# A change to a kernel

A Trainium2 kernel in Tile for eight cores. Each change is traced through the code before it is run; then its result is given, and at the end why.

## The inputs

From the reference program:

~~~python
kernel_name = 'mk_decoder_postln_d1_seqx_r8_5c6ec9'
~~~

The reference program's inputs, by name, type and shape, before any split over the cores:

~~~text
x: bfloat16 [16, 64, 256]
ctx_1024: bfloat16 [16, 64, 128]
L0_attn_Wq: bfloat16 [256, 256]
L0_attn_Wk: bfloat16 [256, 256]
L0_attn_Wv: bfloat16 [256, 256]
L0_attn_Wo: bfloat16 [256, 256]
L0_attn_Wbeta: bfloat16 [256, 16]
L0_attn_ln_w: bfloat16 [16, 16]
L0_attn_ln_b: bfloat16 [16, 16]
L0_attn_Wg1: bfloat16 [256, 16]
L0_attn_Wg2: bfloat16 [16, 256]
L0_attn_norm_w: bfloat16 [256]
L0_xattn_Wq: bfloat16 [256, 2048]
L0_xattn_Wk: bfloat16 [128, 2048]
L0_xattn_Wv: bfloat16 [128, 2048]
L0_xattn_Wo: bfloat16 [2048, 256]
L0_xattn_gq: bfloat16 [128]
L0_xattn_gk: bfloat16 [128]
L0_ffn_w_gate_up: bfloat16 [1408, 256]
L0_ffn_w_down: bfloat16 [256, 704]
~~~

## The kernel

This version passes the check below. Parts that the changes do not touch are left out, as marked.

~~~python
from contextlib import ExitStack, contextmanager
import numpy as np
import ml_dtypes
from concourse import mybir
import concourse.bass as bass
F32 = mybir.dt.float32
BF = mybir.dt.bfloat16
AF = mybir.ActivationFunctionType
OP = mybir.AluOpType
AX = mybir.AxisListType
ENG = mybir.EngineType
MAGIC = 12582912.0
# ... lines 13 to 20 left out
def bc(ap, shape):
    return ap.to_broadcast(shape)
def kernel(tc, ins, outs):
    nc = tc.nc
    V, S, G, T = nc.vector, nc.scalar, nc.gpsimd, nc.tensor
    out = outs[0]
    idx = np.arange(128)
    p16 = idx % 16
    same = (idx[:, None] // 16) == (idx[None, :] // 16)
    trim = np.ones((128, 64), np.float32)
    trim[:, 0:16] = p16[:, None] <= np.arange(16)[None, :]
    cen = (p16[:, None] == np.arange(16)[None, :]) - 1.0 / 16
    selg = np.zeros((128, 128), np.float32)
    selg[idx // 16, idx] = 1.0
    onec = np.zeros((128, 79), np.float32)
    onec[:, [15, 47]] = 1.0
    sel2 = (idx[:, None] % 32) == np.arange(16)[None, :]
    table = np.concatenate([np.eye(128), same, trim, cen, selg, onec, sel2], axis=1).astype(ml_dtypes.bfloat16)
    ctab = nc.inline_tensor(table, name="ctab")
    etab = nc.inline_tensor(np.eye(128).astype(np.float32), name="etab")
    with tc.tile_pool(name="w", bufs=1) as W, tc.tile_pool(name="ps", bufs=1, space=bass.MemoryType.PSUM) as P:
        def sb(shape, dt=F32, name=None):
            return W.tile(shape, dt, name=name)
        _n = [0]
        def ps(dt=F32, n=512, parts=128, tag="g"):
            _n[0] += 1
            return P.tile([parts, n], dt, name=f"{tag}{_n[0]}", tag=tag, bufs={"g": 4, "x": 2}[tag])
        kp = lambda nm: ins[nm][:, :].rearrange("(k p) n -> p k n", p=128)
        hb = lambda nm: ins[nm][:, :].rearrange("(h g) e -> (g e) h", h=2)
        x_sb = sb([128, 256], BF, "x_sb")
        nc.sync.dma_start(out=x_sb[:], in_=ins["x"][:, :, :].rearrange("b t f -> (b t) f"))
        ct = sb([128, 559], BF, "ct")
        nc.scalar.dma_start(out=ct[:], in_=ctab[:, :])
        ident, bdmask, trimask, cenm = ct[:, 0:128], ct[:, 128:256], ct[:, 256:320], ct[:, 320:336]
        selg, onec, sel2 = ct[0:8, 336:464], ct[:, 464:543], ct[0:64, 543:559]
        wk = sb([128, 2, 256], BF, "wk")
        nc.sync.dma_start(out=wk[:], in_=kp("L0_attn_Wk"))
        wbeta = sb([128, 2, 16], BF, "wbeta")
        nc.scalar.dma_start(out=wbeta[:], in_=kp("L0_attn_Wbeta"))
# ... lines 60 to 67 stand in the diff
        w2 = sb([32, 704], BF, "w2")
        nc.sync.dma_start(out=w2[:], in_=ins["L0_ffn_w_down"][:, :])
        wq = sb([128, 2, 256], BF, "wq")
# ... lines 71 to 76 stand in the diff
        nc.gpsimd.dma_start(out=wg2[:], in_=ins["L0_attn_Wg2"][:, :])
        ctx_sb = sb([128, 128], BF, "ctx_sb")
        nc.sync.dma_start(out=ctx_sb[:], in_=ins["ctx_1024"][:, :, :].rearrange("b t f -> (b t) f"))
        xwk = sb([128, 2048], BF, "xwk")
        nc.sync.dma_start(out=xwk[:], in_=ins["L0_xattn_Wk"][:, :])
        gq = sb([128, 1], BF, "gq")
        nc.gpsimd.dma_start(out=gq[:], in_=ins["L0_xattn_gq"][:].rearrange("(p o) -> p o", o=1))
        gk = sb([128, 1], BF, "gk")
        nc.gpsimd.dma_start(out=gk[:], in_=ins["L0_xattn_gk"][:].rearrange("(p o) -> p o", o=1))
        nw = sb([128, 2], BF, "nw")
        nc.gpsimd.dma_start(out=nw[:], in_=ins["L0_attn_norm_w"][:].rearrange("(j r) -> r j", j=2))
# ... lines 88 to 90 left out
        nc.sync.dma_start(out=xwv[:], in_=ins["L0_xattn_Wv"][:, :])
# ... lines 92 to 94 left out
        nc.sync.dma_start(out=xwo[:], in_=ins["L0_xattn_Wo"][:, :].rearrange("(h p) n -> p h n", p=128))
        eyef = sb([128, 128], F32, "eyef")
        nc.sync.dma_start(out=eyef[:], in_=etab[:, :])
        def const(val, nm, dt=F32):
            t = sb([128, 1], dt, nm)
            G.memset(t[:], val)
            return t
        eps6 = const(1e-6, "eps6")
        eps5 = const(1e-5, "eps5")
        ones = const(1.0, "ones", BF)
        nmag = const(-MAGIC, "nmag")
        nl128 = const(-float(np.log(128.0)), "nl128")
        ln2 = const(float(np.log(2.0)), "ln2")
        def rsqrt(outap, inap, scale, eps, tmp):
            S.activation(tmp, inap, AF.Ln, bias=eps, scale=scale)
            return S.activation(outap, tmp, AF.Exp, scale=-0.5)
        def sigmoid(outap, inap, clampt, bias=0.0):
            V.tensor_scalar(clampt, inap, -1.0, 40.0, OP.mult, OP.min)
            S.activation(clampt, clampt, AF.Exp)
            S.activation(clampt, clampt, AF.Ln, bias=1.0)
            return S.activation(outap, clampt, AF.Exp, scale=-1.0, bias=bias)
        H2 = lambda ap, fh: ap.rearrange("p (c f x) -> p c f x", c=4, f=2)[:, :, fh, :]
        C = lambda t, c: t[:, 64 * c:64 * c + 64]
        fe = lambda ap: ap.rearrange("p (f e) -> p f e", f=4)
        b16 = lambda ap: bc(ap.unsqueeze(2), [128, 4, 16])
        bd = lambda nm, cs: {c: sb([128, 4, 128], BF, f"{nm}{c}") for c in cs}
        t0b, keb, knb, vb = bd("t0b", range(4)), bd("keb", range(4)), bd("knb", (1, 2, 3)), bd("vb", range(4))
        v4 = [sb([128, 64], BF, f"v{c}") for c in range(4)]
        aq = [sb([128, 4, 4 - c, 16], BF, f"aq{c}") for c in range(4)]
        ch = {c: sb([128, 3, 64], F32, f"ch{c}") for c in (1, 2, 3)}
        akk = {(a, c): sb([128, 4, 128], BF, f"akk{a}{c}") for c in (1, 2, 3) for a in range(c)}
        M = {}
        def proj(p, off, lhs):
            for fh in range(2):
                for k in range(2):
                    T.matmul(H2(p[:, off:off + 256], fh), lhs(k, fh), xT[:, k, :], start=k == 0, stop=k == 1)
        def expand(eng, dst, src):
            return eng.tensor_tensor(out=dst[:].rearrange("p f (g d) -> p f g d", g=8),
                                     in0=bc(src.rearrange("p (f d) -> p f d", f=4).unsqueeze(2), [128, 4, 8, 16]),
# ... lines 134 to 156 stand in the diff
            pav = pa[:, 0:64 * n].rearrange("p (f x) -> p f x", f=4)
            for f in range(4):
                T.matmul(pav[:, f, :], keb[c][:, f, :], qTn[:].rearrange("p (c f t) -> p c f t", c=4, f=4)[:, c:4, f, :], start=True, stop=True)
            return lambda: V.tensor_tensor(out=aq[c][:].rearrange("p f c t -> p f (c t)"), in0=pav,
                                           in1=bc(trimask[:, 0:16 * n].unsqueeze(1), [128, 4, 16 * n]), op=OP.mult)
        def mm_o(c):
            for f in range(4):
                fs = slice(16 * f, 16 * f + 16)
                if c < 3:
# ... lines 166 to 175 stand in the diff
            V.tensor_reduce(out=s1[:], in_=fe(pb[:, 0, :]), op=OP.add, axis=AX.X)
            lt = sb([128, 4], F32, f"lt{c}")
            rR = sb([128, 2, 4], F32, f"rR{c}")
            S.activation(lt[:], s1[:], AF.Ln, bias=eps6[:], scale=1.0 / 16)
            S.activation(rR[:, 1, :], lt[:], AF.Exp, scale=-1.0)
            M["s", c] = S.activation(rR[:, 0, :], lt[:], AF.Exp, scale=-0.5)
            act()
            V.tensor_tensor(out=pb[:, 3, :], in0=pb[:, 0, :], in1=ch[c][:, 0, :], op=OP.mult)
            s3 = sb([128, 3, 4], F32, f"s3{c}")
            V.tensor_reduce(out=s3[:].rearrange("p k f -> p (k f)"), in_=pb[:, 1:4, :].rearrange("p k (f e) -> p (k f) e", f=4),
                            op=OP.add, axis=AX.X)
            V.scalar_tensor_tensor(out=fe(ch[c][:, 2, :]), in0=b16(s3[:, 0, :]), scalar=-1.0 / 16, in1=fe(pb[:, 1, :]), op0=OP.mult, op1=OP.add)
            hide()
            wt = sb([128, 2, 4], F32, f"wt{c}")
            wz = sb([128, 4], F32, f"wz{c}")
            pz = sb([128, 2, 64], F32, f"pz{c}")
            V.scalar_tensor_tensor(out=wt[:], in0=s3[:, 1:3, :], scalar=1.0 / 16, in1=rR[:], op0=OP.mult, op1=OP.mult)
            V.tensor_tensor(out=pz[:].rearrange("p k (f e) -> p k f e", f=4), in0=ch[c][:, 1:3, :].rearrange("p k (f e) -> p k f e", f=4),
                            in1=bc(rR[:].unsqueeze(3), [128, 2, 4, 16]), op=OP.mult)
# ... lines 195 to 201 stand in the diff
        tr = sb([128, 4, 256], F32, "tr")
        ogT = sb([128, 2, 2, 4, 16], BF, "ogT")
        def post(lo, hi):
            n = hi - lo
            cs = slice(64 * lo, 64 * hi)
            pQf = (pQ if lo == 0 else pQ3)[:, 0:n, :].rearrange("p c x -> p (c x)")
            ov = lambda t: t.rearrange("p (c f t) -> p c f t", c=n, f=4)
            S.activation(sqb[:, 0, cs], pQf, AF.Square)
            pr = ps()
            T.matmul(pr[:, 0:64 * n], bdmask, sqb[:, 0, cs], start=True, stop=True)
            yield
            V.tensor_tensor(out=og[:, cs], in0=pQf, in1=wsig[:, cs], op=OP.mult)
            yield
            rsqrt(tr[:, 1, cs], pr[:, 0:64 * n], 1.0 / 16, eps6[:], tr[:, 0, cs])
            yield
            V.tensor_tensor(out=og[:, cs], in0=og[:, cs], in1=tr[:, 1, cs], op=OP.mult)
            V.tensor_tensor(out=og[:, cs], in0=og[:, cs], in1=qbs[:, cs], op=OP.add)
            yield
            S.activation(sqb[:, 1, cs], og[:, cs], AF.Square)
            pr = ps()
            T.matmul(pr[:, 0:64 * n], bdmask, sqb[:, 1, cs], start=True, stop=True)
            yield
            rsqrt(tr[:, 3, cs], pr[:, 0:64 * n], 1.0 / 16, eps6[:], tr[:, 2, cs])
            yield
            V.tensor_tensor(out=ogT[:, :, :, lo:hi, :].rearrange("p f b c t -> p c (f b) t"), in0=ov(og[:, cs]), in1=ov(tr[:, 3, cs]), op=OP.mult)
            yield
        cT = sb([128, 128], BF, "cT")
        gqk = sb([128, 1], F32, "gqk")
        kTr = sb([128, 16, 128], BF, "kTr")
        xsq = sb([128, 16, 128], BF, "xsq")
        kTx = sb([128, 16, 128], BF, "kTx")
        vN = sb([128, 2, 8, 128], BF, "vN")
        hs = lambda t, g: t[:, 4 * g:4 * g + 4, :].rearrange("p h x -> p (h x)")
        def mm_k(g):
            pk = ps(tag="x")
            for i in range(4):
                h = 4 * g + i
# ... lines 239 to 245 stand in the diff
        def mm_kb(g):
            pk = ps(tag="x")
            for i in range(4):
                T.matmul(pk[:, 128 * i:128 * i + 128], bc(sel2[:, 4 * g + i:4 * g + i + 1], [64, 128]), xrh[:], start=True, stop=True)
# ... lines 250 to 256 stand in the diff
            return lambda: S.copy(vN[:, b, 4 * q:4 * q + 4, :].rearrange("p h d -> p (h d)"), pv[:])
        am1, am2 = sb([88, 2], F32, "am1"), sb([32, 1], F32, "am2")
        sc1, sc2 = sb([88, 2], F32, "sc1"), sb([32, 1], F32, "sc2")
        iv1, iv2 = sb([88, 2], F32, "iv1"), sb([32, 1], F32, "iv2")
        qq1, qq2 = sb([88, 2, 256], F32, "qq1"), sb([32, 704], F32, "qq2")
        w1q, w2q = sb([88, 2, 256], BF, "w1q"), sb([32, 704], BF, "w2q")
        pay = sb([128, 550], BF, "pay")
# ... lines 264 to 267 left out
        xc = sb([128, 256], F32, "xc")
        xst = sb([128, 6], F32, "xst")
        xmv = sb([128, 2], F32, "xmv")
        with tc.manual_schedule(engines={ENG.PE, ENG.Activation, ENG.DVE, ENG.Pool}):
            xT = sb([128, 2, 128], BF, "xT")
            pt = ps(BF, 1024)
            pt2 = ps(BF, 1024)
            for k, (p, cp) in enumerate(((pt, V.tensor_copy), (pt2, S.copy))):
                T.transpose(p[:, 0:128], x_sb[:, 128 * k:128 * k + 128], ident)
                cp(xT[:, k, :].rearrange("p (c b t) -> p b c t", c=4, b=2), p[:, 0:128].rearrange("p (b c t) -> p b c t", b=2, c=4))
            wbr = sb([128, 2, 256], BF, "wbr")
            V.tensor_copy(wbr[:].rearrange("p k (h e) -> p (k h) e", e=16), bc(wbeta[:].rearrange("p k h -> p (k h)").unsqueeze(2), [128, 32, 16]))
            pK, pV, pQB = ps(), ps(), ps()
            proj(pK, 0, lambda k, fh: wk[:, k, 128 * fh:128 * fh + 128])
            proj(pQB, 256, lambda k, fh: wbr[:, k, 128 * fh:128 * fh + 128])
            ksq = sb([128, 256], BF, "ksq")
            S.activation(ksq[:], pK[:, 0:256], AF.Square)
            V.tensor_reduce(out=am1[:], in_=w1[:], op=OP.max, axis=AX.X, apply_absolute_value=True)
            beta = sb([128, 256], F32, "beta")
            clamp(beta[:], pQB[:, 256:512])
            pks = ps(tag="x")
            T.matmul(pks[:, 0:256], bdmask, ksq[:], start=True, stop=True)
            pw2n = ps(tag="x")
            T.matmul(pw2n[:, 0:32], selg, lnn[:].rearrange("p h e -> p (h e)"), start=True, stop=True)
            proj(pQB, 0, lambda k, fh: wq[:, k, 128 * fh:128 * fh + 128])
            proj(pV, 0, lambda k, fh: wv[:, k, 128 * fh:128 * fh + 128])
            pg1 = ps(tag="x")
            for k in range(2):
                T.matmul(pg1[0:16, 0:128], wg1[:, k, :], xT[:, k, :], start=k == 0, stop=k == 1)
# ... lines 297 to 323 stand in the diff
            cenw = sb([128, 2, 2, 16], BF, "cenw")
            lbd = sb([128, 2, 128], BF, "lbd")
            for fh in range(2):
                G.tensor_scalar(cenf[:, fh, :], cenm, lnf[:, 0, fh:fh + 1], 0.0, OP.mult, OP.add)
# ... lines 328 to 482 stand in the diff
            tq = sb([128, 16], F32, "tq")
            rq = sb([128, 16], F32, "rq")
            def mm_xq(g):
                pq = ps()
                for i in range(4):
# ... lines 488 to 496 stand in the diff
            pT = sb([128, 8, 128], BF, "pT")
            oT = sb([128, 16, 128], BF, "oT")
            sm = sb([128, 16, 64], F32, "sm")
            ex = sb([128, 16, 64], F32, "ex")
            mx = sb([128, 16], F32, "mx")
            nb = sb([128, 16], F32, "nb")
            den = sb([128, 16], F32, "den")
# ... lines 504 to 506 left out
            def mm_s(g):
                psx[g] = ps()
                for i in range(4):
                    h = 4 * g + i
                    for b in range(2):
                        T.matmul(psx[g][64 * b:64 * b + 64, 64 * i:64 * i + 64], qTx[:, h, 64 * b:64 * b + 64], kTx[:, h, 64 * b:64 * b + 64], start=True, stop=True)
            sv = lambda g: psx[g][:, 0:256].rearrange("p (h x) -> p h x", h=4)
            def s_max(g):
                V.tensor_reduce(out=H4(mx, g), in_=sv(g), op=OP.max, axis=AX.X)
            def s_sub(g):
# ... lines 517 to 522 stand in the diff
            def s_prob(g, eng):
                V.reciprocal(H4(rden, g), H4(den, g))
                eng.tensor_tensor(out=H4(prob, g), in0=H4(ex, g), in1=bc(H4(rden, g).unsqueeze(2), [128, 4, 64]), op=OP.mult)
            def s_fused(h):
                S.activation(ex[:, h, :], psx[h // 4][:, 64 * (h % 4):64 * (h % 4) + 64], AF.Exp, scale=rq[:, h:h + 1], bias=nb[:, h:h + 1], accum_out=den[:, h:h + 1])
            def mm_p(g):
                pp = ps(BF, 1024, tag="x")
                for i in range(2):
                    T.transpose(pp[:, 128 * i:128 * i + 128], prob[:, 4 * g + 2 * i:4 * g + 2 * i + 2, :].rearrange("p h x -> p (h x)"), ident)
                S.copy(pT[:, 2 * g:2 * g + 2, :].rearrange("p h x -> p (h x)"), pp[:, 0:256])
            def mm_ov(g):
                po2 = [ps(tag="x"), ps(tag="x")]
                for i in range(4):
                    h = 4 * g + i
                    hp, par = h // 2, 64 * (h % 2)
# ... lines 538 to 567 stand in the diff
            G.tensor_tensor(out=wf[:], in0=xwo[:, :, 0:128], in1=xwo[:, :, 128:256], op=OP.add)
# ... lines 569 to 601 stand in the diff
                    T.transpose(pw[:, 176 * k + 88 * i:176 * k + 88 * i + 88], w1q[:, i, 128 * k:128 * k + 128], ident[0:88, 0:88])
            pw2 = ps(BF, 1024)
# ... lines 604 to 636 stand in the diff
            V.tensor_copy(mu2[:], pO[:, 256:257])
            V.scalar_tensor_tensor(out=y2[:], in0=pO[:, 0:256], scalar=mu2[:], in1=x1[:], op0=OP.subtract, op1=OP.add)
        def sumsq_ln(y, nm):
            junk = sb([128, 256], BF, nm + "j")
            s = sb([128, 1], F32, nm + "s")
            S.activation(junk[:], y, AF.Square, accum_out=s[:])
            l = sb([128, 1], F32, nm + "l")
            S.activation(l[:], s[:], AF.Ln, bias=eps5[:], scale=1.0 / 256)
            rr = sb([128, 1], F32, nm + "r")
            S.activation(rr[:], l[:], AF.Exp, scale=-0.5)
            return l, rr
        with tc.collective(replica_groups=[list(range(8))], shared_outs=[wall[:]], sems=1) as cc:
            (recv,) = cc.sems
            cc.remote_dma_broadcast_einops(wall[:], pay[:], remote_sem=recv, repeat="R p f -> S p R f")
            cc.wait_inc(recv, 16, acquire=[wall[:]])
        wms = sb([128, 6], F32, "wms")
        V.tensor_reduce(out=wms[:], in_=wall[:, :, 544:550].rearrange("p r i -> p i r"), op=OP.add, axis=AX.X)
# ... lines 654 to 657 left out
        V.tensor_reduce(out=ax[:], in_=y2[:], op=OP.max, axis=AX.X, apply_absolute_value=True)
# ... lines 659 to 661 left out
        V.reciprocal(ia[:], axc[:])
        ix = sb([128, 1], F32, "ix")
        V.scalar_tensor_tensor(out=ix[:], in0=r2[:], scalar=1e8, in1=ia[:], op0=OP.mult, op1=OP.min)
        xr = sb([128, 256], F32, "xr")
        V.tensor_scalar(xr[:], y2[:], ix[:], MAGIC, OP.mult, OP.add)
        sx = sb([128, 1], F32, "sx")
        V.tensor_tensor(out=sx[:], in0=axc[:], in1=r2[:], op=OP.mult)
        V.tensor_scalar(sx[:], sx[:], 1e-8, None, OP.max)
        x2 = sb([128, 256], F32, "x2")
        G.tensor_scalar(x2[:], y2[:], r2[:], 0.0, OP.mult, OP.add)
        px = ps()
        for k in range(2):
            T.transpose(px[:, 128 * k:128 * k + 128], xr[:, 128 * k:128 * k + 128], eyef[:])
        xqT = sb([128, 2, 128], BF, "xqT")
        V.tensor_scalar(xqT[:].rearrange("p k x -> p (k x)"), px[:, 0:256], MAGIC, None, OP.subtract)
        gp, up = [], []
        for t in range(2):
            for lst, base in ((gp, 0), (up, 4)):
                p = ps()
                for k in range(2):
                    T.matmul(p[:, 0:352], xqT[:, k, :], wall[:, base + 2 * t:base + 2 * t + 2, 176 * k:176 * k + 176], start=k == 0, stop=k == 1)
# ... lines 683 to 686 left out
        for t in range(2):
            sl = slice(352 * t, 352 * t + 352)
            sil = S.activation(ee[:, sl], gp[t][:, 0:352], AF.Silu, scale=sx[:])
            V.tensor_tensor(out=hh[:, sl], in0=ee[:, sl], in1=up[t][:, 0:352], op=OP.mult)
            V.tensor_reduce(out=ah2[:, t:t + 1], in_=hh[:, sl], op=OP.max, axis=AX.X, apply_absolute_value=True)
        with tc.issue_after(sil.ins):
            S.preload_act_table_set("natural_log_exp_and_others")
        ah = sb([128, 1], F32, "ah")
        V.tensor_tensor(out=ah[:], in0=ah2[:, 0:1], in1=ah2[:, 1:2], op=OP.max)
# ... lines 696 to 699 left out
        V.reciprocal(ih[:], sh[:])
        V.tensor_tensor(out=ih[:], in0=ih[:], in1=sx[:], op=OP.mult)
        hT = sb([128, 6, 128], BF, "hT")
        pd = ps()
        for t in range(2):
            n3 = 384 if t == 0 else 320
            V.tensor_scalar(hh[:, 384 * t:384 * t + n3], hh[:, 384 * t:384 * t + n3], ih[:], MAGIC, OP.mult, OP.add)
            ph = ps()
            for i in range(3):
                ii = 3 * t + i
                n = 128 if ii < 5 else 64
                T.transpose(ph[0:n, 128 * i:128 * i + 128], hh[:, 128 * ii:128 * ii + n], eyef[:])
            if t == 0:
                S.activation(hT[:, 0:3, :].rearrange("p k x -> p (k x)"), ph[:, 0:384], AF.Identity, bias=nmag[:])
            else:
                V.tensor_scalar(hT[:, 3:5, :].rearrange("p k x -> p (k x)"), ph[:, 0:256], MAGIC, None, OP.subtract)
                V.tensor_scalar(hT[0:64, 5, :], ph[0:64, 256:384], MAGIC, None, OP.subtract)
        for i in range(6):
            n = 128 if i < 5 else 64
            T.matmul(pd[:, 0:256], hT[0:n, i, :], wall[0:n, :, 352 + 32 * i:384 + 32 * i], start=i == 0, stop=i == 5, skip_group_check=True)
        for i in range(6):
            n = 128 if i < 5 else 64
            T.matmul(pd[:, 256:257], hT[0:n, i, :], wmb[0:n, i:i + 1], start=False, stop=i == 5, skip_group_check=True)
        y3 = sb([128, 256], F32, "y3")
        V.scalar_tensor_tensor(out=y3[:], in0=pd[:, 0:256], scalar=sh[:], in1=x2[:], op0=OP.mult, op1=OP.add)
        m3 = sb([128, 1], F32, "m3")
        nm3 = sb([128, 1], F32, "nm3")
        V.tensor_tensor(out=m3[:], in0=pd[:, 256:257], in1=sh[:], op=OP.mult)
# ... lines 728 to 730 left out
        S.activation(jk[:], y3[:], AF.Square, bias=nm3[:], accum_out=s3s[:])
        l3 = sb([128, 1], F32, "l3")
        r3 = sb([128, 1], F32, "r3")
        rsqrt(r3[:], s3s[:], 1.0 / 256, eps5[:], l3[:])
# ... lines 735 to 742 left out
~~~

## The check

Each version is built for the chip and then run in the instruction-level simulator with its race detector on. The run must end, and the outputs must be finite and agree with the reference within bounds. A version can fail by a data race, a semaphore race, a deadlock, NaN or inf, wrong values, a read of memory that it has not written, or a refusal by the build. The simulator fills memory that was never written with NaN and refuses most reads of bytes that still belong to an earlier tile. Tile gives a tile its slot at its first write; tiles of one tag take their slots in the order in which the code first writes them, while other ready work may be reordered; a deadlock over slots is found when the kernel is built.

## Change 1, to the kernel above

~~~diff
--- before.py
+++ after.py
@@ -60,8 +60,6 @@
         lnt = sb([128, 2, 2], BF, "lnt")
         nc.gpsimd.dma_start(out=lnt[:, 0, :], in_=hb("L0_attn_ln_w"))
         nc.gpsimd.dma_start(out=lnt[:, 1, :], in_=hb("L0_attn_ln_b"))
-        lnn = sb([8, 2, 16], BF, "lnn")
-        nc.scalar.dma_start(out=lnn[:], in_=ins["L0_attn_ln_w"][:, :].rearrange("(h g) e -> g h e", h=2))
         S.preload_act_table_set("natural_log_exp_and_others")
         w1 = sb([88, 2, 256], BF, "w1")
         nc.sync.dma_start(out=w1[:], in_=ins["L0_ffn_w_gate_up"][:, :].rearrange("(i p) n -> p i n", p=88))
@@ -71,6 +69,8 @@
         nc.sync.dma_start(out=wq[:], in_=kp("L0_attn_Wq"))
         wv = sb([128, 2, 256], BF, "wv")
         nc.sync.dma_start(out=wv[:], in_=kp("L0_attn_Wv"))
+        lnn = sb([8, 2, 16], BF, "lnn")
+        nc.gpsimd.dma_start(out=lnn[:], in_=ins["L0_attn_ln_w"][:, :].rearrange("(h g) e -> g h e", h=2))
         wg1 = sb([128, 2, 16], BF, "wg1")
         nc.gpsimd.dma_start(out=wg1[:], in_=kp("L0_attn_Wg1"))
         wg2 = sb([16, 256], BF, "wg2")
@@ -134,23 +134,30 @@
                                      in1=bc(bdmask.rearrange("p (g d) -> p g d", g=8).unsqueeze(1), [128, 4, 8, 16]), op=OP.mult)
         def clamp(outap, inap):
             V.tensor_scalar(outap, inap, -1.0, 40.0, OP.mult, OP.min)
-        def mm_c(c):
+        def mm_cb(c):
             p = P.tile([128, 64], F32, name="pC0", tag="kh", bufs=1) if c == 0 else ps()
             for f in range(4):
-                for n, (l, e) in enumerate(((t0b[c][:, f, :], 0), (t0b[c][:, f, :], 1), (lbd[:, f // 2, :], 0), (lbd[:, f // 2, :], 1))):
-                    T.matmul(p[:, 16 * f:16 * f + 16], l, cenw[:, f // 2, e, :], start=n == 0, stop=n == 3)
+                for e in range(2):
+                    T.matmul(p[:, 16 * f:16 * f + 16], lbd[:, f // 2, :], cenw[:, f // 2, e, :], start=f == 0 and e == 0, stop=False, skip_group_check=True)
+            return p
+        def mm_ct(c, p):
+            for f in range(4):
+                for e in range(2):
+                    T.matmul(p[:, 16 * f:16 * f + 16], t0b[c][:, f, :], cenw[:, f // 2, e, :], start=False, stop=e == 1, skip_group_check=True)
             return p
         def mm_a(c1, c):
             pa = ps()
             for f in range(4):
                 T.matmul(pa[:, 128 * f:128 * f + 128], keb[c1][:, f, :], knb[c][:, f, :], start=True, stop=True)
             return lambda: S.copy(akk[c1, c][:].rearrange("p f x -> p (f x)"), pa[:])
-        def mm_kh(c):
-            kh = P.tile([128, 64], F32, name=f"kh{c}", tag="kh", bufs=1)
-            M["kh", c] = kh
-            for f in range(4):
-                for c1 in range(c):
-                    M["t", c] = T.matmul(kh[:, 16 * f:16 * f + 16], akk[c1, c][:, f, :], v4[c1][:, 16 * f:16 * f + 16], start=c1 == 0, stop=c1 == c - 1)
+        def mm_kh(c, c1):
+            if c1 == 0:
+                M["kh", c] = (P.tile([128, 64], F32, name=f"kh{c}", tag="kh", bufs=1),
+                              ps() if c == 3 else P.tile([128, 64], F32, name=f"khd{c}", tag="q", bufs=1))
+            for p in M["kh", c]:
+                for f in range(4):
+                    T.matmul(p[:, 16 * f:16 * f + 16], akk[c1, c][:, f, :], v4[c1][:, 16 * f:16 * f + 16],
+                             start=c1 == 0 and f == 0, stop=c1 == c - 1, skip_group_check=True)
         def mm_q(c):
             n = 4 - c
             pa = ps()
@@ -166,10 +173,11 @@
                     T.matmul(pQ[:, c:3, fs], vb[c][:, f, :], aq[c][:, f, 0:3 - c, :], start=(c == 0 and f == 0), stop=True, skip_group_check=True)
                 T.matmul(pQ3[:, 0, fs], vb[c][:, f, :], aq[c][:, f, 3 - c, :], start=(c == 0 and f == 0), stop=True, skip_group_check=True)
         def chain(c, hide, act, pre=None):
-            kh = M["kh", c]
+            kha, kh = M["kh", c]
+            kh = kh[:, 0:64]
             pb = sb([128, 4, 64], F32, f"pb{c}")
-            S.activation(pb[:, 0, :], kh[:], AF.Square)
-            V.tensor_tensor(out=pb[:, 1:3, :], in0=bc(kh[:].unsqueeze(1), [128, 2, 64]), in1=ch[c][:, 0:2, :], op=OP.mult)
+            S.activation(pb[:, 0, :], kha[:], AF.Square)
+            V.tensor_tensor(out=pb[:, 1:3, :], in0=bc(kh.unsqueeze(1), [128, 2, 64]), in1=ch[c][:, 0:2, :], op=OP.mult)
             if pre:
                 pre()
             s1 = sb([128, 4], F32, f"s1{c}")
@@ -195,7 +203,7 @@
             V.tensor_tensor(out=wz[:], in0=wt[:, 0, :], in1=wt[:, 1, :], op=OP.add)
             V.tensor_tensor(out=pz[:, 0, :], in0=pz[:, 0, :], in1=pz[:, 1, :], op=OP.add)
             V.tensor_tensor(out=wz[:], in0=wz[:], in1=rR[:, 1, :], op=OP.mult)
-            V.tensor_tensor(out=fe(pz[:, 1, :]), in0=fe(kh[:]), in1=b16(wz[:]), op=OP.mult)
+            V.tensor_tensor(out=fe(pz[:, 1, :]), in0=fe(kh), in1=b16(wz[:]), op=OP.mult)
             M["v", c] = V.tensor_tensor(out=v4[c][:], in0=pz[:, 0, :], in1=pz[:, 1, :], op=OP.subtract)
         og = sb([128, 256], F32, "og")
         sqb = sb([128, 2, 256], BF, "sqb")
@@ -239,7 +247,7 @@
                 T.matmul(pk[:, 128 * i:128 * i + 128], xwk[:, 128 * h:128 * h + 128], cT[:], start=True, stop=True)
             return lambda: S.copy(hs(kTr, g), pk[:])
         def k_sq(g):
-            V.tensor_tensor(out=hs(xsq, g), in0=hs(kTr, g), in1=hs(kTr, g), op=OP.mult)
+            G.tensor_tensor(out=hs(xsq, g), in0=hs(kTr, g), in1=hs(kTr, g), op=OP.mult)
         def mm_ks(g):
             for h in range(4 * g, 4 * g + 4):
                 T.matmul(pks2[0:64, 0:128], onec[:, 15 - h:79 - h], xsq[:, h, :], start=h == 0, stop=h == 15)
@@ -250,7 +258,7 @@
             return lambda: V.scalar_tensor_tensor(out=hs(kTx, g), in0=hs(kTr, g), scalar=gqk[:], in1=pk[:], op0=OP.mult, op1=OP.mult)
         def mm_v(n):
             b, q = n // 2, n % 2
-            pv = ps(tag="x")
+            pv = ps()
             xv = xwv[:].rearrange("p (q h i d) -> p q i h d", q=2, h=4, i=2)
             for i in range(2):
                 T.matmul(pv[64 * i:64 * i + 64, :], cT[:, 64 * b:64 * b + 64], xv[:, q, i, :, :], start=True, stop=True)
@@ -297,27 +305,23 @@
             V.tensor_reduce(out=am2[:], in_=w2[:], op=OP.max, axis=AX.X, apply_absolute_value=True)
             ktl = sb([128, 256], F32, "ktl")
             rk = sb([128, 256], F32, "rk")
-            for c in (1, 2, 3):
-                S.activation(ch[c][:, 0, :].rearrange("p (h b e) -> p h b e", h=2, b=2),
-                             bc(pw2n[:, 0:32].rearrange("p (h e) -> p h e", h=2).unsqueeze(2), [128, 2, 2, 16]), AF.Square)
             S.activation(ktl[:], pks[:, 0:256], AF.Ln, bias=eps6[:])
             S.activation(beta[:], beta[:], AF.Exp)
             S.activation(rk[:], ktl[:], AF.Exp, scale=-0.5)
             S.activation(beta[:], beta[:], AF.Ln, bias=1.0)
             sq = sb([128, 256], F32, "sq")
-            clamp(sq[:], pQB[:, 0:256])
             g1T = sb([16, 128], BF, "g1T")
             S.copy(g1T[:], pg1[0:16, 0:128])
             S.activation(beta[:], beta[:], AF.Exp, scale=-1.0, bias=ln2[:])
-            S.activation(sq[:], sq[:], AF.Exp)
             pg = ps(tag="x")
             for fh in range(2):
                 T.matmul(H2(pg[:, 0:256], fh), wg2[:, 128 * fh:128 * fh + 128], g1T[:], start=True, stop=True)
+            for c in (1, 2, 3):
+                S.activation(ch[c][:, 0, :].rearrange("p (h b e) -> p h b e", h=2, b=2),
+                             bc(pw2n[:, 0:32].rearrange("p (h e) -> p h e", h=2).unsqueeze(2), [128, 2, 2, 16]), AF.Square)
             pc = ps(BF, 1024, tag="x")
             T.transpose(pc[:, 0:128], ctx_sb[:], ident)
-            S.activation(sq[:], sq[:], AF.Ln, bias=1.0)
             S.copy(cT[:], pc[:, 0:128])
-            S.activation(sq[:], sq[:], AF.Exp, scale=-1.0)
             lnf = sb([128, 2, 2], F32, "lnf")
             G.tensor_copy(lnf[:], lnt[:])
             cenf = sb([128, 2, 16], F32, "cenf")
@@ -328,155 +332,169 @@
                 G.tensor_scalar(lbd[:, fh, :], bdmask, lnf[:, 1, fh:fh + 1], 0.0, OP.mult, OP.add)
             G.tensor_copy(cenw[:, :, 0, :], cenf[:])
             G.tensor_tensor(out=cenw[:, :, 1, :], in0=cenf[:], in1=cenw[:, :, 0, :], op=OP.subtract)
+            kTn = sb([128, 256], BF, "kTn")
+            V.tensor_tensor(out=kTn[:], in0=pK[:, 0:256], in1=rk[:], op=OP.mult)
+            clamp(sq[:], pQB[:, 0:256])
+            expand(V, knb[1], C(kTn, 1))
+            expand(G, knb[2], C(kTn, 2))
             lbB = sb([128, 256], F32, "lbB")
             for fh in range(2):
                 G.tensor_copy(H2(lbB[:], fh), bc(lnf[:, 1, fh:fh + 1].unsqueeze(2), [128, 4, 32]))
-            kTn = sb([128, 256], BF, "kTn")
-            V.tensor_tensor(out=kTn[:], in0=pK[:, 0:256], in1=rk[:], op=OP.mult)
-            expand(V, knb[1], C(kTn, 1))
-            expand(G, knb[2], C(kTn, 2))
             kTe = sb([128, 256], BF, "kTe")
             V.scalar_tensor_tensor(out=kTe[:], in0=kTn[:], scalar=-1.0, in1=beta[:], op0=OP.mult, op1=OP.mult)
-            expand(V, keb[0], C(kTe, 0))
-            a01 = mm_a(0, 1)
-            a01()
             t0 = sb([128, 256], BF, "t0")
             V.tensor_tensor(out=t0[:], in0=kTn[:], in1=pV[:, 0:256], op=OP.subtract)
+            expand(V, keb[0], C(kTe, 0))
+            S.activation(sq[:], sq[:], AF.Exp)
+            S.activation(sq[:], sq[:], AF.Ln, bias=1.0)
+            k0 = mm_k(0)
+            pC0 = mm_cb(0)
+            a01 = mm_a(0, 1)
+            k0()
+            k_sq(0)
+            a01()
             expand(V, t0b[0], C(t0, 0))
             expand(G, t0b[2], C(t0, 2))
-            pQ = P.tile([128, 4, 64], F32, name="pQ", tag="q", bufs=1)
-            pC0 = mm_c(0)
+            mm_ct(0, pC0)
             expand(V, t0b[1], C(t0, 1))
             V.tensor_scalar(v4[0][:], pC0[:, 0:64], float(1e-6 ** -0.5), None, OP.mult)
-            mm_kh(1)
-            pC1 = mm_c(1)
+            pC1 = mm_ct(1, mm_cb(1))
             S.copy(ch[1][:, 1, :], pC1[:, 0:64])
+            mm_kh(1, 0)
+            S.activation(sq[:], sq[:], AF.Exp, scale=-1.0)
             expand(V, keb[1], C(kTe, 1))
             expand(G, keb[2], C(kTe, 2))
             expand(G, knb[3], C(kTn, 3))
-            a12, a02 = mm_a(1, 2), mm_a(0, 2)
-            k0 = mm_k(0)
+            a02, a12 = mm_a(0, 2), mm_a(1, 2)
             sig = sb([128, 256], F32, "sig")
             qTn = sb([128, 256], BF, "qTn")
+            pC2 = mm_cb(2)
             def act1():
                 a02()
                 a12()
-                pC2 = mm_c(2)
-                S.activation(sig[:], sig[:], AF.Exp)
+                mm_ct(2, pC2)
                 S.copy(ch[2][:, 1, :], pC2[:, 0:64])
-            def hide1():
-                V.tensor_tensor(out=qTn[:], in0=sq[:], in1=pQB[:, 0:256], op=OP.mult)
-            chain(1, hide1, act1, lambda: clamp(sig[:], pg[:, 0:256]))
-            k0()
+            chain(1, lambda: None, act1)
             expand(G, vb[0], v4[0][:])
             expand(G, t0b[3], C(t0, 3))
+            mm_kh(2, 0)
+            mm_kh(2, 1)
+            V.tensor_tensor(out=qTn[:], in0=sq[:], in1=pQB[:, 0:256], op=OP.mult)
+            clamp(sig[:], pg[:, 0:256])
+            k1 = mm_k(1)
             q0 = mm_q(0)
-            mm_kh(2)
-            q0()
-            q1 = mm_q(1)
             a03, a13, a23 = mm_a(0, 3), mm_a(1, 3), mm_a(2, 3)
-            k1 = mm_k(1)
+            pC3 = mm_cb(3)
             def act2():
                 a03()
                 a13()
                 a23()
-                pC3 = mm_c(3)
-                S.activation(sig[:], sig[:], AF.Ln, bias=1.0)
+                mm_ct(3, pC3)
                 S.copy(ch[3][:, 1, :], pC3[:, 0:64])
-                S.activation(sig[:], sig[:], AF.Exp, scale=-1.0)
-            chain(2, q1, act2)
+                S.activation(sig[:], sig[:], AF.Exp)
+            chain(2, lambda: None, act2)
             expand(G, vb[1], v4[1][:])
             expand(G, keb[3], C(kTe, 3))
-            mm_kh(3)
-            q2 = mm_q(2)
+            mm_kh(3, 0)
+            mm_kh(3, 1)
+            mm_kh(3, 2)
+            q0()
+            expand(V, vb[2], v4[2][:])
+            q1 = mm_q(1)
+            pQ = P.tile([128, 4, 64], F32, name="pQ", tag="q", bufs=1)
             pQ3 = ps()[:, 0:64].unsqueeze(1)
             wsig = sb([128, 256], F32, "wsig")
             qbs = sb([128, 256], F32, "qbs")
             G.tensor_tensor(out=qbs[:], in0=qTn[:], in1=lbB[:], op=OP.add)
+            g0 = post(0, 3)
+            def act3():
+                S.activation(sig[:], sig[:], AF.Ln, bias=1.0)
+                S.activation(sig[:], sig[:], AF.Exp, scale=-1.0)
+                k1()
+            chain(3, q1, act3)
+            k2 = mm_k(2)
+            q2 = mm_q(2)
             for fh in range(2):
                 G.tensor_scalar(H2(wsig[:], fh), H2(sig[:], fh), lnf[:, 0, fh:fh + 1], 0.0, OP.mult, OP.add)
             G.tensor_tensor(out=qbs[:], in0=qbs[:], in1=sig[:], op=OP.mult)
-            expand(V, vb[2], v4[2][:])
+            k_sq(1)
             q2()
-            q3 = mm_q(3)
             mm_o(0)
             mm_o(1)
             mm_o(2)
-            g0 = post(0, 3)
-            def act3():
-                k1()
-                next(g0)
-            chain(3, q3, act3)
             expand(V, vb[3], v4[3][:])
+            q3 = mm_q(3)
+            q3()
             mm_o(3)
             next(g0)
+            k2()
+            next(g0)
+            next(g0)
             g3 = post(3, 4)
-            next(g0)
-            k2 = mm_k(2)
-            k2()
-            next(g3)
-            next(g0)
-            V.tensor_scalar(sc1[:], am1[:], 1.0 / 127.0, 1e-8, OP.mult, OP.max)
-            V.tensor_scalar(sc2[:], am2[:], 1.0 / 127.0, 1e-8, OP.mult, OP.max)
-            V.reciprocal(iv1[:], sc1[:])
-            V.reciprocal(iv2[:], sc2[:])
             next(g3)
             next(g0)
             next(g3)
-            k_sq(0)
-            next(g0)
-            next(g3)
-            k3 = mm_k(3)
             next(g3)
             next(g0)
-            next(g3)
-            k3()
             G.tensor_copy(nwf[:], nw[:])
             for j in range(2):
                 G.tensor_scalar(wop[:, j, 0:256], woa[:, j, :], nwf[:, j:j + 1], 0.0, OP.mult, OP.add)
+            next(g3)
+            next(g3)
+            next(g0)
             V.tensor_reduce(out=wsum[:], in_=wop[:, :, 0:256], op=OP.add, axis=AX.X)
+            next(g3)
+            next(g0)
             V.tensor_scalar(wop[:, :, 256], wsum[:], 1.0 / 256, None, OP.mult)
             next(g3)
+            k3 = mm_k(3)
+            k3()
             py = ps()
             for j in range(2):
                 T.matmul(py[:, 0:257], ogT[:, j, :, :, :].rearrange("p b c t -> p (b c t)"), wop[:, j, :], start=j == 0, stop=j == 1)
-            for i in range(2):
-                G.tensor_scalar(qq1[:, i, :], w1[:, i, :], iv1[:, i:i + 1], MAGIC, OP.mult, OP.add)
-                G.tensor_scalar(w1q[:, i, :], qq1[:, i, :], MAGIC, sc1[:, i:i + 1], OP.subtract, OP.mult)
-            G.tensor_scalar(qq2[:], w2[:], iv2[:], MAGIC, OP.mult, OP.add)
-            G.tensor_scalar(w2q[:], qq2[:], MAGIC, sc2[:], OP.subtract, OP.mult)
-            G.memset(pay[64:128, 512:544], 0.0)
             V.bn_stats(out=xst[:], in_=x_sb[:])
-            k_sq(1)
+            k_sq(2)
+            k_sq(3)
+            G.tensor_tensor(out=gqk[:], in0=gq[:], in1=gk[:], op=OP.mult)
+            G.tensor_scalar(gqk[:], gqk[:], float(1.0 / np.sqrt(128.0)), 0.0, OP.mult, OP.add)
+            V.tensor_scalar(sc1[:], am1[:], 1.0 / 127.0, 1e-8, OP.mult, OP.max)
             V.bn_aggr(out=xmv[:], in_=xst[:])
+            V.tensor_scalar(sc2[:], am2[:], 1.0 / 127.0, 1e-8, OP.mult, OP.max)
             V.tensor_scalar(xc[:], x_sb[:], xmv[:, 0:1], None, OP.subtract)
+            pks2 = P.tile([64, 128], F32, name="pks2", tag="kh", bufs=1)
+            for g in range(3):
+                mm_ks(g)
             y1b = sb([128, 256], BF, "y1b")
             y1 = sb([128, 256], F32, "y1")
             mu1 = sb([128, 1], F32, "mu1")
+            vv0, vv1 = mm_v(0), mm_v(1)
+            vv0()
             V.tensor_copy(mu1[:], py[:, 256:257])
-            k_sq(2)
+            V.reciprocal(iv1[:], sc1[:])
+            V.reciprocal(iv2[:], sc2[:])
             V.scalar_tensor_tensor(out=y1b[:], in0=py[:, 0:256], scalar=mu1[:], in1=xc[:], op0=OP.subtract, op1=OP.add)
-            pks2 = P.tile([64, 128], F32, name="pks2", tag="kh", bufs=1)
-            for g in range(3):
-                mm_ks(g)
+            vv1()
+            mm_ks(3)
             x1T = sb([128, 2, 128], BF, "x1T")
             p1 = ps(BF, 1024)
             for k in range(2):
                 T.transpose(p1[:, 128 * k:128 * k + 128], y1b[:, 128 * k:128 * k + 128], ident)
-            S.copy(x1T[:].rearrange("p k x -> p (k x)"), p1[:, 0:256])
-            k_sq(3)
-            V.scalar_tensor_tensor(out=y1[:], in0=py[:, 0:256], scalar=mu1[:], in1=xc[:], op0=OP.subtract, op1=OP.add)
-            mm_ks(3)
             xtl = sb([64, 128], F32, "xtl")
             xrr = sb([64, 128], F32, "xrr")
             xrh = sb([64, 128], BF, "xrh")
             rsqrt(xrr[:], pks2[:], 1.0 / 128, eps5[0:64, :], xtl[:])
+            S.copy(x1T[:].rearrange("p k x -> p (k x)"), p1[:, 0:256])
+            V.scalar_tensor_tensor(out=y1[:], in0=py[:, 0:256], scalar=mu1[:], in1=xc[:], op0=OP.subtract, op1=OP.add)
             V.tensor_copy(xrh[:], xrr[:])
             V.tensor_tensor(out=xrh[32:64, :], in0=xrr[32:64, :], in1=xrh[32:64, :], op=OP.subtract)
             n1j, n1s, l1, r1 = sb([128, 256], BF, "n1j"), sb([128, 1], F32, "n1s"), sb([128, 1], F32, "l1"), sb([128, 1], F32, "r1")
             R1d, hl1, x1 = sb([128, 1], F32, "R1d"), sb([128, 1], F32, "hl1"), sb([128, 256], F32, "x1")
-            G.tensor_tensor(out=gqk[:], in0=gq[:], in1=gk[:], op=OP.mult)
-            G.tensor_scalar(gqk[:], gqk[:], float(1.0 / np.sqrt(128.0)), 0.0, OP.mult, OP.add)
+            for i in range(2):
+                G.tensor_scalar(qq1[:, i, :], w1[:, i, :], iv1[:, i:i + 1], MAGIC, OP.mult, OP.add)
+                G.tensor_scalar(w1q[:, i, :], qq1[:, i, :], -MAGIC, sc1[:, i:i + 1], OP.add, OP.mult)
+            G.tensor_scalar(qq2[:], w2[:], iv2[:], MAGIC, OP.mult, OP.add)
+            G.tensor_scalar(w2q[:], qq2[:], -MAGIC, sc2[:], OP.add, OP.mult)
+            G.memset(pay[64:128, 512:544], 0.0)
             qTx = sb([128, 16, 128], BF, "qTx")
             sqT = sb([128, 16, 128], BF, "sqT")
             pss = P.tile([128, 16], F32, name="pss", tag="q", bufs=1)
@@ -488,9 +506,10 @@
                     h = 4 * g + i
                     for k in range(2):
                         T.matmul(pq[:, 128 * i:128 * i + 128], xwq[:, k, 128 * h:128 * h + 128], x1T[:, k, :], start=k == 0, stop=k == 1)
-                S.copy(hs(qTx, g), pq[:])
+                return lambda: S.copy(hs(qTx, g), pq[:])
             def q_sq(g):
                 V.tensor_tensor(out=hs(sqT, g), in0=hs(qTx, g), in1=hs(qTx, g), op=OP.mult)
+            def mm_pss(g):
                 for h in range(4 * g, 4 * g + 4):
                     T.matmul(pss[:, h:h + 1], sqT[:, h, :], ones[:], start=True, stop=True)
             prob = sb([128, 16, 64], BF, "prob")
@@ -517,6 +536,7 @@
                 V.tensor_tensor(out=H4(sm, g), in0=sv(g), in1=bc(H4(mx, g).unsqueeze(2), [128, 4, 64]), op=OP.subtract)
             def s_mul(g, eng):
                 eng.tensor_tensor(out=H4(sm, g), in0=H4(sm, g), in1=bc(H4(rq, g).unsqueeze(2), [128, 4, 64]), op=OP.mult)
+            def s_exp(g):
                 S.activation(H4(ex, g), H4(sm, g), AF.Exp)
             def s_den(g):
                 V.tensor_reduce(out=H4(den, g), in_=H4(ex, g), op=OP.add, axis=AX.X)
@@ -538,30 +558,46 @@
                     for b in range(2):
                         T.matmul(po2[i % 2][:, 128 * (i // 2) + 64 * b:128 * (i // 2) + 64 * b + 64], vN[par:par + 64, b, hp, :],
                                  pT[par:par + 64, hp, 64 * b:64 * b + 64], start=True, stop=True)
-                for par, cp in enumerate((V.tensor_copy, S.copy)):
-                    cp(oT[:, 4 * g + par:4 * g + 4:2, :], po2[par][:, 0:256].rearrange("p (h x) -> p h x", h=2))
+                def evac():
+                    for par, cp in enumerate((V.tensor_copy, S.copy)):
+                        cp(oT[:, 4 * g + par:4 * g + 4:2, :], po2[par][:, 0:256].rearrange("p (h x) -> p h x", h=2))
+                return evac
             def mm_w(g):
                 for h in range(4 * g, 4 * g + 4):
                     T.matmul(pO[:, 0:256], oT[:, h, :], xwo[:, h, :], start=h == 0, stop=h == 15, skip_group_check=True)
                     T.matmul(pO[:, 256:257], oT[:, h, :], womb[:, h:h + 1], start=False, stop=h == 15, skip_group_check=True)
+            def rq_part(lo, hi):
+                S.activation(tq[:, lo:hi], pss[:, lo:hi], AF.Ln, bias=eps5[:], scale=R1d[:])
+                S.activation(rq[:, lo:hi], tq[:, lo:hi], AF.Exp, scale=-0.5, bias=hl1[:])
+            e0 = mm_xq(0)
             kb0, kb1 = mm_kb(0), mm_kb(1)
+            e1 = mm_xq(1)
             kb0()
+            S.activation(n1j[:], y1[:], AF.Square, accum_out=n1s[:])
+            e0()
             kb1()
-            mm_xq(0)
+            q_sq(0)
             kb2 = mm_kb(2)
-            q_sq(0)
+            e1()
+            mm_pss(0)
+            mm_s(0)
             kb2()
-            mm_xq(1)
+            q_sq(1)
+            e2 = mm_xq(2)
+            S.activation(l1[:], n1s[:], AF.Ln, bias=eps5[:], scale=1.0 / 256)
+            s_max(0)
             kb3 = mm_kb(3)
-            q_sq(1)
-            kb3()
-            S.activation(n1j[:], y1[:], AF.Square, accum_out=n1s[:])
-            mm_s(0)
-            mm_xq(2)
-            S.activation(l1[:], n1s[:], AF.Ln, bias=eps5[:], scale=1.0 / 256)
-            S.activation(r1[:], l1[:], AF.Exp, scale=-0.5)
+            mm_pss(1)
+            mm_s(1)
             S.activation(R1d[:], l1[:], AF.Exp, scale=-1.0, bias=nl128[:])
             S.activation(hl1[:], l1[:], AF.Copy, scale=-0.5)
+            e2()
+            s_sub(0)
+            rq_part(0, 8)
+            q_sq(2)
+            e3 = mm_xq(3)
+            s_max(1)
+            S.activation(r1[:], l1[:], AF.Exp, scale=-0.5)
             G.tensor_scalar(x1[:], y1[:], r1[:], 0.0, OP.mult, OP.add)
             womb = sb([128, 16], BF, "womb")
             wf = sb([128, 16, 128], F32, "wf")
@@ -569,33 +605,18 @@
             for n in (64, 32, 16, 8, 4, 2, 1):
                 G.tensor_tensor(out=wf[:, :, 0:n], in0=wf[:, :, 0:n], in1=wf[:, :, n:2 * n], op=OP.add)
             G.tensor_scalar(womb[:], wf[:, :, 0], 1.0 / 256, 0.0, OP.mult, OP.add)
-            s_max(0)
-            q_sq(2)
-            mm_xq(3)
-            vv0, vv1 = mm_v(0), mm_v(1)
-            mm_s(1)
-            s_max(1)
+            s_mul(0, V)
+            kb3()
+            mm_pss(2)
+            mm_s(2)
+            e3()
+            s_exp(0)
             q_sq(3)
-            mm_s(2)
+            s_sub(1)
+            s_max(2)
+            mm_pss(3)
             mm_s(3)
-            S.activation(tq[:], pss[:], AF.Ln, bias=eps5[:], scale=R1d[:])
-            S.activation(rq[:], tq[:], AF.Exp, scale=-0.5, bias=hl1[:])
-            s_sub(0)
-            s_sub(1)
-            vv0()
-            vv1()
-            s_mul(0, V)
             s_mul(1, V)
-            s_max(2)
-            s_max(3)
-            V.scalar_tensor_tensor(out=nb[:, 8:16], in0=mx[:, 8:16], scalar=-1.0, in1=rq[:, 8:16], op0=OP.mult, op1=OP.mult)
-            vv2, vv3 = mm_v(2), mm_v(3)
-            for h in (8, 9):
-                s_fused(h)
-            vv2()
-            vv3()
-            for h in (10, 11):
-                s_fused(h)
             pw = ps(BF, 1024)
             for k in range(2):
                 for i in range(2):
@@ -604,33 +625,49 @@
             for i in range(6):
                 n = 128 if i < 5 else 64
                 T.transpose(pw2[0:n, 32 * i:32 * i + 32], w2q[:, 128 * i:128 * i + n], ident[0:32, 0:32])
+            vv2 = mm_v(2)
+            rq_part(8, 16)
+            s_exp(1)
+            s_den(0)
+            vv2()
+            s_max(3)
+            V.scalar_tensor_tensor(out=nb[:, 8:16], in0=mx[:, 8:16], scalar=-1.0, in1=rq[:, 8:16], op0=OP.mult, op1=OP.mult)
+            vv3 = mm_v(3)
+            s_prob(0, V)
+            for h in (8, 9):
+                s_fused(h)
+            s_den(1)
+            mm_p(0)
+            s_prob(1, V)
+            vv3()
+            for h in (10, 11):
+                s_fused(h)
+            mm_p(1)
+            ov0 = mm_ov(0)
             V.tensor_copy(pay[:, 0:352], pw[:, 0:352])
             V.tensor_copy(pay[:, 352:512], pw2[:, 0:160])
             V.tensor_copy(pay[0:64, 512:544], pw2[0:64, 160:192])
             with nc.allow_low_precision(reason="column means of the quantised weights"):
                 V.tensor_reduce(out=pay[:, 544:550], in_=pay[:, 352:544].rearrange("p (i o) -> p i o", i=6), op=OP.add, axis=AX.X)
-            s_den(0)
-            s_prob(0, V)
-            mm_p(0)
-            s_den(1)
-            s_prob(1, V)
-            mm_p(1)
             s_prob(2, V)
             for h in (12, 13):
                 s_fused(h)
-            mm_ov(0)
+            mm_p(2)
+            ov0()
+            ov1 = mm_ov(1)
             for h in (14, 15):
                 s_fused(h)
+            ov1()
             pO = P.tile([128, 512], F32, name="pO", tag="q", bufs=1)
-            mm_p(2)
-            mm_ov(1)
+            mm_w(0)
+            ov2 = mm_ov(2)
             s_prob(3, V)
-            mm_w(0)
             mm_p(3)
-            mm_ov(2)
+            ov2()
             mm_w(1)
-            mm_ov(3)
             mm_w(2)
+            ov3 = mm_ov(3)
+            ov3()
             mm_w(3)
             y2 = sb([128, 256], F32, "y2")
             mu2 = sb([128, 1], F32, "mu2")
~~~

### Trace

1. Hunks in order.
- lnn: its load moves from the scalar queue to the gpsimd queue, same bytes, later place.
- mm_c is split into mm_cb (lbd part) and mm_ct (t0b part). mm_kh takes c1 and writes two banks: tag kh, and tag q (c=1,2) or g (c=3).
- chain squares kha and multiplies kh. k_sq moves to Pool. mm_v moves from tag x to g.
- The ch squares and the sq clamp and activations move later.
- The middle section is reordered: pC, a, q, k, post, mm_ks, mm_v. w1q/w2q add -MAGIC instead of subtracting MAGIC.
- mm_xq returns its evacuation, q_sq is split from mm_pss, s_exp from s_mul, rq_part(lo, hi) replaces one rq, and mm_ov returns evac.

2. Banks: g 4 + x 2 + kh 1 + q 1 = 8. The new khd tiles reuse tag q, so no bank is added. Each `[128, 64]` F32 tile takes one bank.

3. Does mm_cb/mm_ct accumulate correctly? `start=f == 0 and e == 0` fires once per bank. The Trainium skill's PSUM page says a first matmul clears the written-bits of the whole bank in its quadrants. For f=1 columns 16:32 are then clear, so e=0 overwrites and e=1 adds. mm_ct, all start=False, adds to 64 set columns. Each p owns its bank, so matmuls elsewhere in between do not disturb it. The sum has the same four terms.

4. mm_kh: for c=3, c1=0 starts kh3 at f=0 and khd3 at f=0; f=1..3 overwrite cleared columns; c1=1 and c1=2 add. `M["kh", c]` is made only at c1=0, and `kh[:, 0:64]` fits both the 64-wide and the 512-wide tile. ACT reads kha and DVE reads kh, in different banks. DVE's other operand ch is SBUF, so there is one PSUM input.

5. Tag x at the start. pks and pw2n are live when pg1 is written. ktl's Ln frees pks and needs only the pks matmul, so pg1 proceeds. pg needs g1T, whose copy frees pg1. pc takes the slot that the moved ch squares free; ACT reaches them after g1T and beta, neither of which waits for pc. No cycle.

6. Tag g, early. pK, pQB, pV, a01 make four; kTn frees pK, t0 frees pV, and a01() frees its slot. pC1 goes after S.copy. Before chain 1: pQB, a02, a12, pC2 make four again, with pC1 freed by a copy earlier on ACT.

7. Does pC3 deadlock? Live before it: q0's pa, a03, a13, a23, so `pC3 = mm_cb(3)` is a fifth tile and its releases stand later in the code, in act2. ACT's path to `a03()` is Square of kha (kh2 matmuls precede q0 on PE), then Ln of s1, from DVE. DVE needs khd2 and ch[2], also earlier on PE. Nothing there waits for pC3 or later PE work. So a03 is copied, pC3 gets the slot, and mm_ct(3) follows. A stall, no cycle.

8. kh and q tags: kh1 waits for v4[0]'s read of pC0; kh2 for Square of kh1; khd2 for chain 1's last pz read; pQ for chain 2's. khd3 in g finds room once the a copies and ch[3] copy run. Each is earlier on its engine than anything PE must still supply.

9. post generators: seven yields each. g0 is advanced 1 after mm_o(3), 2 and 3 after k2(), 4 after the first g3, 5 before nwf, then 6 and 7: seven. g3 is advanced 3, then 2 before g0's sixth, then 1, then 1: seven. Both ogT parts are written before py. sig is finished in act3, before wsig and qbs read it; lbB precedes qbs.

10. Moved reads on kTr: k0, k1 (act3), k2, k3 copies each stand before k_sq(0), k_sq(1), k_sq(2), k_sq(3). Pool's operands there are SBUF bf16, so its lack of PSUM access is not touched. mm_ks(3) comes after k_sq(3), so h=15 closes the group. pks2 takes kh after kh3's Square. gqk, iv1 and iv2 are written before their uses. Adding -12582912.0 equals subtracting it.

11. mm_xq/mm_s: e0() before q_sq(0), mm_s(0); kb0() before it too. e1(), kb1() precede mm_s(1); e2(), kb2() precede mm_s(2); e3(), kb3() precede mm_s(3). q_sq(g) precedes mm_pss(g) in all four.

12. Can rq_part(0, 8) collide with mm_pss(2) in the pss bank? Columns differ but the bank is one. Tile serializes two engines on one bank of one tensor, so PE waits for ACT's Ln. That Ln needs mm_pss(0) and (1), R1d, and nothing after mm_pss(2). Closed. rq_part(8, 16) runs before nb[:, 8:16], after s_max(2) and s_max(3).

13. Tag g at mm_v(2): psx2, psx3, pw, pw2 are live, four, so `vv2 = mm_v(2)` is a fifth. On ACT `vv2()` stands before s_fused(8), so psx2 cannot be freed first. Does pw free? DVE's road to `V.tensor_copy(pay[:, 0:352], pw[:, 0:352])` is s_den(0), s_max(3), nb, s_prob(0), s_den(1), s_prob(1). These need s_exp(0), rq_part(8, 16), s_exp(1), all before vv2() on ACT, and psx3, which PE wrote earlier. No s_fused result and no ov evacuation is needed. pw is freed, mm_v(2) runs, then the two pw2 copies free another slot for mm_v(3). ACT resumes. A long stall without a cycle.

14. Tag x at mm_p(2): ov0's two po2 tiles fill it, and mm_p(2)'s own S.copy precedes ov0's S.copy on ACT. Even heads, however, go through `V.tensor_copy`; on DVE that follows s_prob(2), which needs den 8..11, already on ACT ahead of mm_p(2). po2[0] is freed, pp is written, ACT copies it, then po2[1]. The same holds at mm_p(3) with ov2: s_prob(3) then the DVE copy. ov1 needs both slots, freed by those ACT copies.

15. Remaining reads: vN for b=1 is filled by vv2 and vv3 before mm_ov(0); pT of each group precedes its mm_ov; oT precedes mm_w; womb is complete before mm_w(0). pO takes q after rq_part(8, 16). lnn is loaded before the selg matmul under the same name; Tile supplies that wait. Lines 504 to 506 (psx, rden, H4) are left out and unchanged.

16. Weighing: no wrong count and no unwritten read was found. The riskiest places are the fifth live g tile at mm_v(2) and the full x tag at mm_p(2). The pay copy of pw closes the first, and the DVE half of evac the second. The forecast is that the version passes; the remaining risk is a slot cycle at those points.

Verdict before the run: it passes the check (chance of passing: 80 in 100).

### Result

The version passed the check.

## Why change 1 passed

A near version deadlocked:

~~~text
concourse.bass_interp.DeadlockException: Deadlock detected!
Tile x10_274 (needed by I-275, InstMatmult from kernel.py::320) is waiting for a slot of tag 'x' of pool 'ps' (bufs=2); all of that tag's slots are held by x7_247, x9_271.
If the tiles on a line above must be live at the same time, raise bufs= for their tag or give some of them another tag.
Core 0, ins I-276, InstTensorCopy from kernel.py::321 deadlocked waiting for instruction I-275, InstMatmult from kernel.py::320 to complete in instruction I-276
Core 0, ins I-277, InstActivation from kernel.py::323 deadlocked waiting for instruction I-276, InstTensorCopy from kernel.py::321 to start in instruction I-277
[cut]
~~~

From that version to this one:

~~~diff
--- before.py
+++ after.py
@@ -317,10 +317,10 @@
             for fh in range(2):
                 T.matmul(H2(pg[:, 0:256], fh), wg2[:, 128 * fh:128 * fh + 128], g1T[:], start=True, stop=True)
+            for c in (1, 2, 3):
+                S.activation(ch[c][:, 0, :].rearrange("p (h b e) -> p h b e", h=2, b=2),
+                             bc(pw2n[:, 0:32].rearrange("p (h e) -> p h e", h=2).unsqueeze(2), [128, 2, 2, 16]), AF.Square)
             pc = ps(BF, 1024, tag="x")
             T.transpose(pc[:, 0:128], ctx_sb[:], ident)
             S.copy(cT[:], pc[:, 0:128])
-            for c in (1, 2, 3):
-                S.activation(ch[c][:, 0, :].rearrange("p (h b e) -> p h b e", h=2, b=2),
-                             bc(pw2n[:, 0:32].rearrange("p (h e) -> p h e", h=2).unsqueeze(2), [128, 2, 2, 16]), AF.Square)
             lnf = sb([128, 2, 2], F32, "lnf")
             G.tensor_copy(lnf[:], lnt[:])
@@ -394,5 +394,4 @@
                 S.activation(sig[:], sig[:], AF.Exp)
             chain(2, lambda: None, act2)
-            k_sq(1)
             expand(G, vb[1], v4[1][:])
             expand(G, keb[3], C(kTe, 3))
@@ -419,4 +418,5 @@
                 G.tensor_scalar(H2(wsig[:], fh), H2(sig[:], fh), lnf[:, 0, fh:fh + 1], 0.0, OP.mult, OP.add)
             G.tensor_tensor(out=qbs[:], in0=qbs[:], in1=sig[:], op=OP.mult)
+            k_sq(1)
             q2()
             mm_o(0)
~~~

The tightest place is pool tag x, with two slots, in the start section. In code order pks, pw2n, pg1, pg and pc take it. Ln into ktl frees the slot of pks, and `S.copy(g1T[:], pg1[0:16, 0:128])` frees that of pg1. That leaves pw2n and pg live when pc is first written by `T.transpose(pc[:, 0:128], ctx_sb[:], ident)`.

pg is read only by `clamp(sig[:], pg[:, 0:256])`, much later, so pw2n must go. Its only readers are the three Square activations into ch. Here they stand before `S.copy(cT[:], pc[:, 0:128])` on the Activation engine, so they run without pc, free the slot and let the transpose start.

The near version put them after that copy. The message fits: x10_274 waits while x7_247 and x9_271 hold both slots, which counts out as pc, pw2n and pg. I-276, the copy, waits for I-275, the transpose. I-277, the activation at line 323, waits for I-276; by the numbering of the first hunk, line 323 of the near version is the Square. The deciding rule comes from the code and the message: `tc.manual_schedule` names Activation, and the message shows I-277 waiting for I-276 to start. The kernel before the change had the Squares ahead of the ktl Ln, which protected it. The other line that differs, `k_sq(1)`, has no part in this message: its move puts it behind `k1()` in act3, which writes the group of kTr that it reads.

On a chip. No chip run of this version is shown, and a pass in the simulator leaves that open.

The trace in hindsight. The forecast was right. Step 5 decided it: "pc takes the slot that the moved ch squares free", with ACT reaching them without waiting for pc. The near run confirms that these reads are what pc needs. Step 16 ranked mm_v(2) and mm_p(2) as riskier and did not name pc. Recounts hold: seven yields and seven advances for g0 and for g3; four live g tiles (psx2, psx3, pw, pw2) before mm_v(2); both x slots filled by ov0 before mm_p(2), the first freed by the DVE half of evac. Step 12 errs on one order: `rq_part(8, 16)` stands before `s_max(3)`, not after it; the nb line follows both, so nothing turned on it. The pass settles the slot doubts of steps 7, 13 and 14 for the build. Step 15 left lines 504 to 506 unseen; the verdict did not rest on them.

To carry over. When reads of a PSUM tile are moved later in a manually ordered kernel, list the live tiles of its tag at each following first write, and check that the releasing read stands, on its engine, ahead of any instruction that waits for that new tile.
